# A change to a kernel

A Trainium2 kernel in Tile for eight cores. Each change is traced through the code before it is run; then its result is given, and at the end why.

## The inputs

From the reference program:

~~~python
kernel_name = 'mk_macaron_d2_jaxref_r4_cdb059'
~~~

The reference program's inputs, by name, type and shape, before any split over the cores:

~~~text
L0_attn_emb: bfloat16 [8, 512, 256]
L0_attn_W1: bfloat16 [256, 256]
L0_attn_W2: bfloat16 [256, 256]
L0_attn_W3: bfloat16 [256, 256]
L0_attn_Wo: bfloat16 [256, 256]
L0_ffn_gate_w: bfloat16 [2, 256]
L0_ffn_w1: bfloat16 [2, 256, 1024]
L0_ffn_b1: bfloat16 [2, 1024]
L0_ffn_w2: bfloat16 [2, 1024, 256]
L0_ffn_b2: bfloat16 [2, 256]
L0_ffn_sw1: bfloat16 [256, 1024]
L0_ffn_sb1: bfloat16 [1024]
L0_ffn_sw2: bfloat16 [1024, 256]
L0_ffn_sb2: bfloat16 [256]
L1_attn_Wq: bfloat16 [256, 1024]
L1_attn_Wk: bfloat16 [256, 256]
L1_attn_Wv: bfloat16 [256, 256]
L1_attn_Wo: bfloat16 [1024, 256]
L1_ffn_w_gate: bfloat16 [704, 256]
L1_ffn_w_up: bfloat16 [704, 256]
L1_ffn_w_down: bfloat16 [256, 704]
~~~

## The kernel

This version passes the check below.

~~~python
import math
import numpy as np
import ml_dtypes
import concourse.bass as bass
import concourse.tile as tile
from concourse import mybir
BF = mybir.dt.bfloat16
F32 = mybir.dt.float32
U16 = mybir.dt.uint16
U32 = mybir.dt.uint32
I32 = mybir.dt.int32
ALU = mybir.AluOpType
ACTF = mybir.ActivationFunctionType
AX = mybir.AxisListType
ALL = ("core_a", "core_b", "hbm")
def input_shard_spec():
    return {
        "L0_attn_emb": (ALL, None, None),
        "L1_ffn_w_down": (ALL, None),
    }
def _consts():
    ident = np.eye(128, dtype=np.float32)
    r0 = np.zeros((128, 128), np.float32)
    for i in range(0, 128, 2):
        r0[i + 1, i] = -1.0
        r0[i, i + 1] = 1.0
    r1 = np.zeros((128, 128), np.float32)
    for h in range(0, 128, 64):
        for i in range(32):
            r1[h + i + 32, h + i] = -1.0
            r1[h + i, h + i + 32] = 1.0
    mats = np.concatenate([ident, r0, r1], axis=1).astype(ml_dtypes.bfloat16)
    inv0 = (1.0 / 10000.0 ** (np.arange(0, 32, 2, dtype=np.float32) / np.float32(32))).astype(np.float32)
    t0 = (np.arange(64)[None, :] * 8 + np.arange(8)[:, None]).astype(np.float32)
    f0 = np.repeat(inv0, 2)[:, None, None] * t0[None]
    f0 = np.tile(f0.reshape(32, 512), (4, 1)).astype(np.float32)
    inv1 = (1.0 / 10000.0 ** (np.arange(0, 64, 2, dtype=np.float32) / np.float32(64))).astype(np.float32)
    f1 = np.concatenate([inv1, inv1])[:, None] * np.arange(512, dtype=np.float32)[None]
    f1 = np.tile(f1, (2, 1)).astype(np.float32)
    tabs = np.concatenate([np.cos(f0), np.sin(f0), np.cos(f1), np.sin(f1)], axis=1).astype(ml_dtypes.bfloat16)
    return mats, tabs
class K:
    pass
def kernel(tc: tile.TileContext, ins: dict, outs: list) -> None:
    nc = tc.nc
    from contextlib import ExitStack
    with ExitStack() as ctx:
        _build(ctx, tc, nc, ins, outs)
def _build(ctx, tc, nc, ins, outs):
    P = 128
    out = outs[0]
    cst = ctx.enter_context(tc.tile_pool(name="cst", bufs=1))
    wk = ctx.enter_context(tc.tile_pool(name="wk", bufs=2))
    sm = ctx.enter_context(tc.tile_pool(name="sm", bufs=4))
    ps = ctx.enter_context(tc.psum_pool(name="ps", bufs=1))
    phase = {"first": True}
    SLOTS = {
        "hp": (0, 1, 3),
        "ac": (3, 1, 1),
        "sb": (4, 1, 4),
        "hq": (0, 1, 3),
        "ad": (3, 1, 1),
        "se": (0, 2, 1),
        "st": (0, 2, 2),
        "fc": (0, 1, 2),
        "fd": (2, 1, 2),
        "sf": (0, 1, 2),
        "pr": (2, 1, 2),
        "acc": (4, 1, 2),
        "fa": (4, 1, 2),
        "fb": (6, 1, 2),
    }
    def bank(tag, shape=(512,), dtype=F32):
        b, _, n = SLOTS[tag]
        return ps.tile([P, *shape], dtype, name=tag, tag=tag, bufs=n, offset=b * 2048)
    def acc(tag="acc"):
        return bank("sb" if phase["first"] else tag)
    def trp(cols, tag="acc"):
        return bank("sb" if phase["first"] else tag, (cols * 2 // 2,), BF)
    mats_np, tabs_np = _consts()
    mats_d = nc.inline_tensor(mats_np, name="c_mats")
    tabs_d = nc.inline_tensor(tabs_np, name="c_tabs")
    pid = nc.sync.partition_id()
    blk = tc.block(schedule_with_timeline_sim=True)
    blk.__enter__()
    xb16 = cst.tile([P, 4, 256], BF, name="xb16")
    xv = ins["L0_attn_emb"][0, :, :].rearrange("(t p) e -> p t e", p=P)
    nc.sync.dma_start(xb16[:, 0:2, :], xv[:, 0:2, :])
    gw = cst.tile([P, 2, 256], BF, name="gw")
    nc.scalar.dma_start(gw[:], ins["L0_ffn_gate_w"][:, :].partition_broadcast(P))
    mats = cst.tile([P, 384], BF, name="mats")
    nc.scalar.dma_start(mats[:], mats_d[:, :])
    ident = mats[:, 0:128]
    nc.sync.dma_start(xb16[:, 2:4, :], xv[:, 2:4, :])
    bias_r = cst.tile([24, 128], BF, name="bias_r")
    nc.scalar.dma_start(bias_r[0:16, :], ins["L0_ffn_b1"][:, :].rearrange("e (j p) -> (e j) p", p=P))
    nc.scalar.dma_start(bias_r[16:24, :], ins["L0_ffn_sb1"][:].rearrange("(j p) -> j p", p=P))
    b2r = cst.tile([3, 256], BF, name="b2r")
    nc.scalar.dma_start(b2r[0:2, :], ins["L0_ffn_b2"][:, :])
    nc.scalar.dma_start(b2r[2:3, :], ins["L0_ffn_sb2"][:].rearrange("(o n) -> o n", o=1))
    w1 = []
    w2 = []
    for e in range(3):
        a = cst.tile([P, 2, 1024], BF, name=f"w1_{e}")
        b = cst.tile([P, 8, 256], BF, name=f"w2_{e}")
        src1 = ins["L0_ffn_sw1"][:, :] if e == 2 else ins["L0_ffn_w1"][e, :, :]
        src2 = ins["L0_ffn_sw2"][:, :] if e == 2 else ins["L0_ffn_w2"][e, :, :]
        w1.append((a, src1))
        w2.append((b, src2))
    for e in (2, 0, 1):
        nc.sync.dma_start(w1[e][0][:], w1[e][1].rearrange("(k p) n -> p k n", p=P))
        nc.sync.dma_start(w2[e][0][:], w2[e][1].rearrange("(j p) n -> p j n", p=P))
    w1 = [a for a, _ in w1]
    w2 = [a for a, _ in w2]
    gu_raw = cst.tile([88, 2, 256], BF, name="gu_raw")
    for i, nm in enumerate(("L1_ffn_w_gate", "L1_ffn_w_up")):
        v = ins[nm][:, :].rearrange("(b j) k -> j b k", j=16)
        for jj in range(2):
            nc.sync.dma_start(
                gu_raw[jj * 44 : (jj + 1) * 44, i, :], v[bass.ds(pid * 2 + jj, 1), :, :].rearrange("o b k -> (o b) k")
            )
    dn_raw = cst.tile([32, 704], BF, name="dn_raw")
    nc.sync.dma_start(dn_raw[:], ins["L1_ffn_w_down"][:, :])
    tabs = cst.tile([P, 4, 512], BF, name="tabs")
    nc.sync.dma_start(tabs[:], tabs_d[:, :].rearrange("p (a f) -> p a f", a=4))
    wa_raw = cst.tile([P, 4, 2, 256], BF, name="wa_raw", tag="every", bufs=2)
    for i, nm in enumerate(("L0_attn_W1", "L0_attn_W2", "L0_attn_W3", "L0_attn_Wo")):
        nc.sync.dma_start(wa_raw[:, i, :, :], ins[nm][:, :].rearrange("(m p) e -> p m e", p=P))
    wq_raw = cst.tile([P, 2, 1024], BF, name="wq_raw", tag="every", bufs=2)
    nc.sync.dma_start(wq_raw[:], ins["L1_attn_Wq"][:, :].rearrange("(k p) n -> p k n", p=P))
    wkv = cst.tile([P, 2, 2, 256], BF, name="wkv")
    nc.sync.dma_start(wkv[:, :, 0, :], ins["L1_attn_Wk"][:, :].rearrange("(k p) n -> p k n", p=P))
    nc.sync.dma_start(wkv[:, :, 1, :], ins["L1_attn_Wv"][:, :].rearrange("(k p) n -> p k n", p=P))
    wo1 = cst.tile([P, 8, 256], BF, name="wo1")
    nc.sync.dma_start(wo1[:], ins["L1_attn_Wo"][:, :].rearrange("(c p) n -> p c n", p=P))
    X = [cst.tile([P, 256], F32, name=f"X{t}") for t in range(4)]
    mhalf = cst.tile([P, 2], F32, name="mhalf")
    nc.gpsimd.memset(mhalf[:], -0.5)
    ones = cst.tile([P, 128], BF, name="ones")
    nc.vector.memset(ones[:], 1.0)
    gd = cst.tile([P, 256], F32, name="gd")
    nc.vector.tensor_sub(gd[:], gw[:, 1, :], gw[:, 0, :])
    bt = trp(32)
    nc.tensor.transpose(bt[:, 0:24], bias_r[:], ident[0:24, 0:24])
    bias = cst.tile([P, 24], F32, name="bias")
    nc.vector.tensor_copy(bias[:], bt[:, 0:24])
    wq = cst.tile([P, 2, 1024], BF, name="wq")
    wo_pm = cst.tile([P, 2, 256], BF, name="wo_pm")
    def ln_stats(src):
        st = sm.tile([P, 6], F32, name="st")
        nc.vector.bn_stats(st[:], src)
        mv = sm.tile([P, 2], F32, name="mv")
        nc.vector.bn_aggr(mv[:], st[:])
        ve = sm.tile([P, 1], F32, name="ve")
        nc.gpsimd.tensor_scalar(ve[:], mv[:, 1:2], 1e-5, None, ALU.add)
        rs = sm.tile([P, 1], F32, name="rs")
        nc.gpsimd.tensor_tensor(rs[:], ve[:], mhalf[:, 0:1], ALU.pow)
        return mv, rs
    def normed(src, dst, mv, rs, act=False):
        if act:
            nb = sm.tile([P, 1], F32, name="nb")
            nc.vector.scalar_tensor_tensor(nb[:], mv[:, 0:1], -1.0, rs[:], ALU.mult, ALU.mult)
            nc.scalar.activation(dst, src, ACTF.Identity, bias=nb[:], scale=rs[:])
            return
        nc.vector.tensor_scalar(dst, src, mv[:, 0:1], rs[:], ALU.subtract, ALU.mult)
    flip = [0]
    def evac(dst, src):
        flip[0] ^= 1
        if flip[0]:
            nc.vector.tensor_copy(dst, src)
        else:
            nc.scalar.copy(dst, src)
    den = cst.tile([P, 96], F32, name="den")
    flags = cst.tile([P, 8, 2], BF, name="flags")
    def guard_send():
        lo = sm.tile([P, 96], BF, name="lo", bufs=1)
        nc.gpsimd.tensor_scalar(lo[:], den[:], 1e-30, None, ALU.is_le)
        hi = sm.tile([P, 96], BF, name="hi", bufs=1)
        nc.gpsimd.tensor_scalar(hi[:], den[:], 1e30, None, ALU.is_lt)
        bad = sm.tile([P, 96], BF, name="bad", bufs=1)
        nc.gpsimd.tensor_tensor(bad[:], hi[:], lo[:], ALU.subtract)
        a = acc()
        nc.tensor.matmul(a[:, 0:96], lhsT=ones[:], rhs=bad[:], start=True, stop=True)
        low = sm.tile([P, 1], F32, name="low", bufs=1)
        nc.vector.tensor_reduce(low[:], a[:, 0:96], axis=AX.X, op=ALU.min)
        fl = sm.tile([P, 2], BF, name="fl", bufs=1)
        nc.vector.tensor_scalar(fl[:], low[:].to_broadcast([P, 2]), -1.0, 128.0, ALU.mult, ALU.add)
        with tc.collective(replica_groups=[list(range(8))], shared_outs=[flags[:]], sems=1) as cc:
            (recv,) = cc.sems
            inc = cc.remote_dma_broadcast_einops(flags[:], fl[:], remote_sem=recv, repeat="R p f -> S p R f")
            cc.wait_inc(recv, inc, acquire=[flags[:]])
    def guard_value():
        m = sm.tile([1, 1], I32, name="anybad", bufs=1)
        nc.vector.tensor_reduce(m[:], flags[0:1, :, :], axis=AX.XY, op=ALU.max)
        return nc.values_load(m[0:1, 0:1], min_val=0, max_val=128)
    def true_max_exp(dst, lhsT, rhs, scale):
        sp = acc("sb" if phase["first"] else "sf")
        w = 512 // len(rhs)
        for i, r in enumerate(rhs):
            nc.tensor.matmul(sp[:, w * i : w * i + w], lhsT=lhsT, rhs=r, start=True, stop=True)
        mx = sm.tile([P, 1], F32, name="mx")
        nc.vector.tensor_reduce(mx[:], sp[:], axis=AX.X, op=ALU.max)
        nm = sm.tile([P, 1], F32, name="nm")
        nc.vector.tensor_scalar(nm[:], mx[:], -scale, None, ALU.mult)
        e = wk.tile([P, 512], BF, name="esafe", tag="A")
        nc.scalar.activation(e[:], sp[:], ACTF.Exp, bias=nm[:], scale=scale)
        tp = trp(512)
        for kt in range(4):
            nc.tensor.transpose(tp[:, kt * 128 : (kt + 1) * 128], e[:, kt * 128 : (kt + 1) * 128], ident)
        nc.scalar.copy(dst, tp[:].rearrange("p (k q) -> p k q", k=4))
    def ffn0_prep(tiles, hold, first):
        nt = len(tiles)
        xTs = wk.tile([P, 2, nt * 128], BF, name=f"xTs{nt}")
        xTe = wk.tile([P, 2, 2, nt * 128], BF, name=f"xTe{nt}")
        hold.append((xTe, xTs))
        src = [xb16[:, t, :] if first else X[t][:] for t in tiles]
        lns = [ln_stats(s) for s in src]
        yield "D", 0.45 * nt, 1.1
        xns = []
        for q in range(nt):
            mv, rs = lns[q]
            xn = wk.tile([P, 3, 256], BF, name="xn3", bufs=3)
            normed(src[q], xn[:, 2, :], mv, rs)
            xns.append(xn)
            tp = trp(256, "hq")
            for k in range(2):
                nc.tensor.transpose(tp[:, k * 128 : (k + 1) * 128], xn[:, 2, k * 128 : (k + 1) * 128], ident)
            nc.scalar.copy(xTs[:, :, q * 128 : (q + 1) * 128], tp[:].rearrange("p (k t) -> p k t", k=2))
            yield "D", 0.35, 0.1
        for q in range(nt):
            mv, rs = lns[q]
            xn = xns[q]
            junk = wk.tile([P, 256], F32, name="junk", bufs=1)
            g = sm.tile([P, 1], F32, name="g")
            nc.vector.scalar_tensor_tensor(
                junk[:], src[q], mv[:, 0:1], gd[:], ALU.subtract, ALU.mult, accum_out=g[:]
            )
            m1 = sm.tile([P, 1], F32, name="m1")
            nc.vector.tensor_scalar(m1[:], g[:], 0.0, None, ALU.is_gt)
            nc.vector.tensor_scalar(xn[:, 1, :], xn[:, 2, :], m1[:], None, ALU.mult)
            nc.vector.tensor_sub(xn[:, 0, :], xn[:, 2, :], xn[:, 1, :])
            yield "D", 0.9, 0.2
            tp = trp(512, "hq")
            for e in range(2):
                for k in range(2):
                    nc.tensor.transpose(
                        tp[:, (e * 2 + k) * 128 : (e * 2 + k + 1) * 128], xn[:, e, k * 128 : (k + 1) * 128], ident
                    )
            nc.vector.tensor_copy(
                xTe[:, :, :, q * 128 : (q + 1) * 128], tp[:].rearrange("p (e k t) -> p e k t", e=2, k=2)
            )
            yield "D", 0.35, 0.1
    def ffn0_main(tiles, hold, first, dve):
        xTe, xTs = hold[0]
        nt = len(tiles)
        ac = bank("ac" if phase["first"] else "ad")
        nc.tensor.matmul(
            ac[:, 0 : nt * 256],
            lhsT=ones[0:3, :],
            rhs=b2r[:, :].unsqueeze(1).to_broadcast([3, nt, 256]),
            start=True,
            stop=False,
        )
        todo = []
        def second(item):
            n, e, j, hT = item
            for q in range(nt):
                nc.tensor.matmul(
                    ac[:, q * 256 : (q + 1) * 256],
                    lhsT=hT[:, q * 128 : (q + 1) * 128],
                    rhs=w2[e][:, j, :],
                    start=False,
                    stop=(n == 23 and q == nt - 1),
                )
        w = nt * 128
        for n in range(24):
            e, j = (2, 0, 1)[n // 8], n % 8
            hp = bank("hp" if phase["first"] else "hq")
            for k in range(2):
                nc.tensor.matmul(
                    hp[:, 0:w],
                    lhsT=w1[e][:, k, j * 128 : (j + 1) * 128],
                    rhs=xTs[:, k, :] if e == 2 else xTe[:, e, k, :],
                    start=(k == 0),
                    stop=(k == 1),
                )
            hT = wk.tile([P, w], BF, name=f"hT{nt}", bufs=6)
            bc = bias[:, e * 8 + j : e * 8 + j + 1]
            if n % dve != dve - 1:
                nc.scalar.activation(hT[:], hp[:, 0:w], ACTF.Relu, bias=bc)
            else:
                nc.vector.tensor_scalar(hT[:], hp[:, 0:w], bc, 0.0, ALU.add, ALU.max)
            todo.append((n, e, j, hT))
            if len(todo) > (3 if nt == 2 else 5):
                second(todo.pop(0))
            yield "P", 0.27 * nt, 0.0
        while todo:
            second(todo.pop(0))
        yield "P", 0.5, 0.4
        for q in range(nt):
            t = tiles[q]
            src = xb16[:, t, :] if first else X[t][:]
            nc.vector.scalar_tensor_tensor(X[t][:], ac[:, q * 256 : (q + 1) * 256], 0.5, src, ALU.mult, ALU.add)
        yield "D", 0.35 * nt, 0.15
    waT = cst.tile([P, 3, 2, 256], BF, name="waT")
    woT = cst.tile([P, 2, 256], BF, name="woT")
    def attn0_weights():
        for m in range(2):
            nc.gpsimd.tensor_copy(
                wo_pm[:, m, :].rearrange("p (q s) -> p q s", q=8),
                wa_raw[:, 3, m, :].rearrange("p (s q) -> p q s", q=8),
            )
        for k in range(2):
            for cp in range(2):
                nc.gpsimd.tensor_copy(
                    wq[:, k, cp * 512 : (cp + 1) * 512].rearrange("p (g e d) -> p g e d", g=4, e=2),
                    wq_raw[:, k, cp * 512 : (cp + 1) * 512].rearrange("p (e g d) -> p g e d", e=2, g=4),
                )
        for i in range(3):
            tp = trp(512, "acc")
            for m in range(2):
                for k in range(2):
                    nc.tensor.transpose(
                        tp[:, k * 256 + m * 128 : k * 256 + (m + 1) * 128],
                        wa_raw[:, i, m, k * 128 : (k + 1) * 128],
                        ident,
                    )
            evac(waT[:, i, :, :], tp[:].rearrange("p (k n) -> p k n", k=2))
            yield 2.0
        tp = trp(512, "acc")
        for m in range(2):
            for kc in range(2):
                nc.tensor.transpose(
                    tp[:, kc * 256 + m * 128 : kc * 256 + (m + 1) * 128],
                    wo_pm[:, m, kc * 128 : (kc + 1) * 128],
                    ident,
                )
        evac(woT[:], tp[:].rearrange("p (k n) -> p k n", k=2))
        yield 0.5
    o0 = cst.tile([P, 4, 256], BF, name="o0")
    def attn0(t, safe=False):
        xT = wk.tile([P, 2, 128], BF, name="xTa")
        mv, rs = ln_stats(X[t][:])
        yield "D", 0.45, 1.1
        xn = wk.tile([P, 256], BF, name="xn1")
        normed(X[t][:], xn[:], mv, rs)
        tp = trp(256)
        for k in range(2):
            nc.tensor.transpose(tp[:, k * 128 : (k + 1) * 128], xn[:, k * 128 : (k + 1) * 128], ident)
        nc.vector.tensor_copy(xT[:], tp[:].rearrange("p (k t) -> p k t", k=2))
        yield "D", 0.6, 0.6
        qk = acc()
        for pb in range(8):
            for k in range(2):
                for w in range(2):
                    for g in range(2):
                        r = 32 * (2 * w + g)
                        nc.tensor.matmul(
                            qk[r : r + 32, pb * 64 : (pb + 1) * 64],
                            lhsT=waT[:, w, k, pb * 32 : (pb + 1) * 32],
                            rhs=xT[:, k, g * 64 : (g + 1) * 64],
                            start=(k == 0),
                            stop=(k == 1),
                            tile_position=(0, r),
                        )
        qkb = wk.tile([P, 512], BF, name="qkb", tag="qkb", bufs=2)
        nc.scalar.copy(qkb[:], qk[:])
        A = wk.tile([P, 512], BF, name="A0", tag="A")
        B = wk.tile([P, 512], BF, name="B0", tag="B")
        nc.vector.tensor_mul(A[:], qkb[:], tabs[:, 0, :])
        nc.vector.tensor_mul(B[:], qkb[:], tabs[:, 1, :])
        yield "P", 0.9, 0.6
        yield "D", 0.7, 0.2
        vp = acc()
        for g in range(2):
            for o in range(2):
                for k in range(2):
                    nc.tensor.matmul(
                        vp[64 * o : 64 * o + 64, g * 128 : (g + 1) * 128],
                        lhsT=xT[:, k, g * 64 : (g + 1) * 64],
                        rhs=waT[:, 2, k, :].rearrange("p (kt o d) -> p o kt d", o=2, d=32)[:, o, :, :],
                        start=(k == 0),
                        stop=(k == 1),
                    )
        v0 = wk.tile([P, 2, 4, 33], BF, name="v0")
        nc.gpsimd.memset(v0[:], 1.0)
        nc.vector.tensor_copy(v0[:, :, :, 0:32], vp[:, 0:256].rearrange("p (g kt d) -> p g kt d", g=2, kt=4))
        yield "P", 0.3, 0.0
        rp = [acc("sb"), acc("sb")]
        for w in range(2):
            m = slice(64 * w, 64 * w + 64)
            nc.tensor.matmul(rp[w][0:64, :], lhsT=ident[:, m], rhs=A[:], start=True, stop=False)
            nc.tensor.matmul(
                rp[w][0:64, :], lhsT=mats[:, 128 + 64 * w : 192 + 64 * w], rhs=B[:], start=False, stop=True
            )
        qkT = wk.tile([64, 2, 512], BF, name="qkT0", bufs=2)
        nc.scalar.copy(
            qkT[:, 0, :].rearrange("p (u b s) -> p b u s", u=2, b=8),
            rp[0][0:64, :].rearrange("p (b u s) -> p b u s", b=8, u=2),
        )
        nc.vector.tensor_copy(qkT[:, 1, :], rp[1][0:64, :])
        yield "P", 1.3, 0.2
        yield "D", 0.9, 0.1
        ex = wk.tile([P, 4, 2, 512], BF, name="ex", tag="ex", bufs=3)
        for g in range(2 if safe else 0):
            for c in range(4):
                true_max_exp(
                    ex[:, :, g, c * 128 : (c + 1) * 128],
                    qkT[32 * g : 32 * g + 32, 0, c * 128 : (c + 1) * 128],
                    [qkT[32 * g : 32 * g + 32, 1, 256 * i : 256 * i + 256] for i in range(2)],
                    1.0 / math.sqrt(8.0),
                )
        for kt in range(0 if safe else 4):
            for g in range(2):
                sp = acc("sb")
                nc.tensor.matmul(
                    sp[:],
                    lhsT=qkT[32 * g : 32 * g + 32, 1, kt * 128 : (kt + 1) * 128],
                    rhs=qkT[32 * g : 32 * g + 32, 0, :],
                    start=True,
                    stop=True,
                )
                nc.scalar.activation(ex[:, kt, g, :], sp[:], ACTF.Exp, scale=1.0 / math.sqrt(8.0))
                yield "A", 0.5, 0.0
        yield 0.3
        ac = acc()
        for g in range(2):
            for c in range(4):
                for kt in range(4):
                    nc.tensor.matmul(
                        ac[:, (c * 2 + g) * 33 : (c * 2 + g + 1) * 33],
                        lhsT=ex[:, kt, g, c * 128 : (c + 1) * 128],
                        rhs=v0[:, g, kt, :],
                        start=(kt == 0),
                        stop=(kt == 3),
                    )
        a = ac[:, 0:264].rearrange("p (c g d) -> p c g d", c=4, g=2)
        rd = den[:, t * 8 : t * 8 + 8].rearrange("p (c g d) -> p c g d", c=4, d=1)
        nc.vector.reciprocal(rd, a[:, :, :, 32:33])
        nc.vector.tensor_mul(
            o0[:, :, t * 64 : t * 64 + 64].rearrange("p c (g d) -> p c g d", g=2),
            a[:, :, :, 0:32],
            rd.to_broadcast([P, 4, 2, 32]),
        )
        yield "P", 0.9, 0.2
        yield "D", 0.5, 0.2
    def attn0_out(u):
        for st in range(2):
            t = u * 2 + st
            f = acc()
            for kc in range(2):
                nc.tensor.matmul(
                    f[:, 0:256],
                    lhsT=woT[:, kc, st * 128 : (st + 1) * 128],
                    rhs=o0[:, u * 2 + kc, :],
                    start=(kc == 0),
                    stop=(kc == 1),
                )
            nc.vector.tensor_add(X[t][:], X[t][:], f[:, 0:256])
        yield 1.0
    def quant_w(dst, src, rows, nb):
        n = nb * 16
        am = sm.tile([P, 44], F32, name="am_w", bufs=2)
        nc.vector.tensor_reduce(am[0:rows, 0:nb], src, axis=AX.X, op=ALU.max, apply_absolute_value=True)
        sc = sm.tile([P, 44], F32, name="sc_w", bufs=2)
        nc.vector.tensor_scalar(sc[0:rows, 0:nb], am[0:rows, 0:nb], 1.0 / 6.0, 1e-12, ALU.mult, ALU.max)
        iv = sm.tile([P, 44], F32, name="iv_w", bufs=2)
        nc.vector.reciprocal(iv[0:rows, 0:nb], sc[0:rows, 0:nb])
        nc.vector.tensor_scalar(iv[0:rows, 0:nb], iv[0:rows, 0:nb], 1.0 - 2.0**-22, None, ALU.mult)
        v = wk.tile([P, 704], F32, name="v_w", bufs=1)
        C = wk.tile([P, 704], F32, name="C_w", bufs=1)
        vv = v[0:rows, 0:n].rearrange("p (b j) -> p b j", j=16)
        cv = C[0:rows, 0:n].rearrange("p (b j) -> p b j", j=16)
        nc.vector.tensor_mul(vv, src, iv[0:rows, 0:nb].unsqueeze(2).to_broadcast([rows, nb, 16]))
        nc.vector.tensor_scalar(
            C[0:rows, 0:n].bitcast(U32), v[0:rows, 0:n].bitcast(U32), 0x7F800000, 0x00400000, ALU.bitwise_and, ALU.bitwise_or
        )
        nc.vector.tensor_scalar(C[0:rows, 0:n], C[0:rows, 0:n], 2.0**22, 1.5 * 2.0**22, ALU.mult, ALU.max)
        nc.vector.tensor_add(v[0:rows, 0:n], v[0:rows, 0:n], C[0:rows, 0:n])
        nc.vector.tensor_sub(v[0:rows, 0:n], v[0:rows, 0:n], C[0:rows, 0:n])
        nc.vector.tensor_mul(dst, vv, sc[0:rows, 0:nb].unsqueeze(2).to_broadcast([rows, nb, 16]))
        yield 3.0
    def quant_a(dst, src, nb, floor=1e-12):
        n = nb * 16
        am = sm.tile([P, 44], F32, name="am")
        nc.vector.tensor_reduce(
            am[:, 0:nb], src.rearrange("p j b -> p b j"), axis=AX.X, op=ALU.max, apply_absolute_value=True
        )
        w = n / 1600
        yield "D", 0.06 + 1.7 * w, 0.13
        sc = sm.tile([P, 44], F32, name="sc")
        nc.vector.tensor_scalar(sc[:, 0:nb], am[:, 0:nb], 1.0 / 6.0, floor, ALU.mult, ALU.max)
        i16 = sm.tile([P, 44], BF, name="i16")
        with nc.allow_low_precision("bf16 reciprocal of the block scale"):
            nc.vector.reciprocal(i16[:, 0:nb], sc[:, 0:nb])
        s16 = sm.tile([P, 44], BF, name="s16")
        nc.gpsimd.tensor_copy(s16[:, 0:nb], sc[:, 0:nb])
        yield "D", 0.2 + 0.5 * w, 0.1
        v = wk.tile([P, 704], BF, name="v_a")
        C = wk.tile([P, 704], BF, name="C_a")
        r = wk.tile([P, 704], BF, name="r_a")
        def jb(x):
            return x[:, 0:n].rearrange("p (j b) -> p j b", j=16)
        def bc(x):
            return x[:, 0:nb].unsqueeze(1).to_broadcast([P, 16, nb])
        nc.vector.tensor_mul(jb(v), src, bc(i16))
        yield "D", 0.06 + 0.86 * w, 0.12
        nc.vector.tensor_scalar(C[:, 0:n].bitcast(U16), v[:, 0:n].bitcast(U16), 0x7F80, 0x0040, ALU.bitwise_and, ALU.bitwise_or)
        yield "D", 0.06 + 0.44 * w, 0.12
        nc.vector.tensor_scalar(C[:, 0:n], C[:, 0:n], 64.0, 96.0, ALU.mult, ALU.max)
        yield "D", 0.06 + 0.44 * w, 0.12
        nc.vector.tensor_add(r[:, 0:n], v[:, 0:n], C[:, 0:n])
        yield "D", 0.06 + 0.86 * w, 0.12
        nc.vector.tensor_sub(r[:, 0:n], r[:, 0:n], C[:, 0:n])
        yield "D", 0.06 + 0.86 * w, 0.12
        nc.vector.tensor_mul(dst, jb(r), bc(s16))
        yield "D", 0.06 + 0.86 * w, 0.2
    NG = 544
    mine = cst.tile([P, NG], BF, name="mine")
    G = cst.tile([P, 8, NG], BF, name="G")
    def fp4_weights():
        nc.gpsimd.memset(mine[:], 0.0)
        guq = cst.tile([88, 2, 256], BF, name="guq")
        for i in range(2):
            yield from quant_w(
                guq[:, i, :].rearrange("p (j b) -> p b j", j=16),
                gu_raw[:, i, :].rearrange("p (b j) -> p b j", j=16),
                88,
                16,
            )
        dnq = cst.tile([32, 704], BF, name="dnq")
        yield from quant_w(
            dnq[:, :].rearrange("p (j b) -> p b j", j=16),
            dn_raw[:, :].rearrange("p (b j) -> p b j", j=16),
            32,
            44,
        )
        tp = trp(544, "acc")
        for i in range(2):
            for k in range(2):
                o = i * 176 + k * 88
                nc.tensor.transpose(tp[:, o : o + 88], guq[:, i, k * 128 : (k + 1) * 128], ident[0:88, 0:88])
        for c in range(6):
            o = 352 + c * 32
            f = min(c * 128, 576)
            nc.tensor.transpose(tp[:, o : o + 32], dnq[:, f : f + 128], ident[0:32, 0:32])
        nc.vector.tensor_copy(mine[:, 0:512], tp[:, 0:512])
        nc.vector.tensor_copy(mine[64:128, 512:544], tp[64:128, 512:544])
        with tc.collective(replica_groups=[list(range(8))], shared_outs=[G[:]], sems=1) as cc:
            (recv,) = cc.sems
            inc = cc.remote_dma_broadcast_einops(G[:], mine[:], remote_sem=recv, repeat="R p f -> S p R f")
            cc.wait_inc(recv, inc, acquire=[G[:]])
        yield 1.0
    def ffn1(t, dst, fa, act=True, gate=None, silu=False):
        mv, rs = ln_stats(X[t][:])
        yield "D", 0.45, 1.1
        xn = wk.tile([P, 256], BF, name="xn4", tag="xn1")
        normed(
            X[t][:].rearrange("p (b j) -> p b j", j=16), xn[:].rearrange("p (j b) -> p b j", j=16), mv, rs, act
        )
        yield "A" if act else "D", 0.45, 0.2
        xq = wk.tile([P, 256], BF, name="xq")
        yield from quant_a(xq[:].rearrange("p (j b) -> p j b", j=16), xn[:].rearrange("p (j b) -> p j b", j=16), 16)
        while gate is not None and gate not in done:
            yield 0.2
        tp = trp(256, fa)
        for k in range(2):
            nc.tensor.transpose(tp[:, k * 128 : (k + 1) * 128], xq[:, k * 128 : (k + 1) * 128], ident)
        xqT = wk.tile([P, 2, 128], BF, name="xqT")
        nc.scalar.copy(xqT[:], tp[:].rearrange("p (k t) -> p k t", k=2))
        yield "P", 0.2, 0.2
        yield "A", 0.3, 0.1
        h = wk.tile([P, 2, 352], BF, name="h1")
        def gate_up(hv, i):
            a = acc(fa)
            for k in range(2):
                nc.tensor.matmul(
                    a[:, 0:352],
                    lhsT=xqT[:, k, :],
                    rhs=G[:, hv * 4 : hv * 4 + 4, i * 176 + k * 88 : i * 176 + (k + 1) * 88],
                    start=(k == 0),
                    stop=(k == 1),
                )
            return a
        for hv in range(2):
            ga = gate_up(hv, 0)
            ua = gate_up(hv, 1)
            yield "P", 1.0, 0.1
            th = wk.tile([P, 352], BF, name="th")
            if silu:
                nc.scalar.activation(th[:], ga[:, 0:352], ACTF.Silu)
            else:
                nc.scalar.activation(th[:], ga[:, 0:352], ACTF.Tanh, scale=0.5)
            if act:
                ub = wk.tile([P, 352], BF, name="ub")
                nc.scalar.copy(ub[:], ua[:, 0:352])
            yield "A", 0.7 if act else 0.35, 0.2
            s = th
            if not silu:
                s = wk.tile([P, 352], BF, name="sg")
                nc.vector.scalar_tensor_tensor(s[:], th[:], 1.0, ga[:, 0:352], ALU.add, ALU.mult)
                yield "D", 0.43, 0.1
            nc.vector.tensor_mul(h[:, hv, :], s[:], ub[:] if act else ua[:, 0:352])
            yield "D", 0.25 if act else 0.43, 0.1
        yield 0.05
        hq = wk.tile([P, 704], BF, name="hq")
        yield from quant_a(hq[:].rearrange("p (j b) -> p j b", j=16), h[:].rearrange("p a (j b) -> p (a j) b", j=8), 44, 1e-12 if silu else 2e-12)
        tp = trp(768, fa)
        for c in range(6):
            f = min(c * 128, 576)
            nc.tensor.transpose(tp[:, c * 128 : (c + 1) * 128], hq[:, f : f + 128], ident)
        hT = wk.tile([P, 6, 128], BF, name="hqT")
        nc.scalar.copy(hT[:], tp[:].rearrange("p (c t) -> p c t", c=6))
        yield "P", 0.6, 0.2
        yield "A", 0.7, 0.2
        a = acc(fa)
        for c in range(6):
            nc.tensor.matmul(
                a[:, 0:256],
                lhsT=hT[:, c, :],
                rhs=G[:, :, 352 + c * 32 : 352 + (c + 1) * 32],
                start=(c == 0),
                stop=(c == 5),
            )
        yield "P", 1.0, 0.2
        nc.vector.scalar_tensor_tensor(dst, a[:, 0:256], 0.5 if silu else 0.25, X[t][:], ALU.mult, ALU.add)
        yield "D", 0.35, 0.15
    qTt = [cst.tile([P, 8, 128], BF, name=f"qT{t}") for t in range(4)]
    kTt = [cst.tile([P, 2, 128], BF, name=f"kT{t}") for t in range(4)]
    v1t = [cst.tile([P, 4, 65], BF, name=f"v1_{t}") for t in range(4)]
    xT1t = [None] * 4
    PRE = ("pr", "pr", "fa", "fb")
    def rotate1(t, dst, A, B, n, copy):
        rp = acc(PRE[t])
        nc.tensor.matmul(rp[:, 0 : n * 128], lhsT=ident, rhs=A, start=True, stop=False)
        nc.tensor.matmul(rp[:, 0 : n * 128], lhsT=mats[:, 256:384], rhs=B, start=False, stop=True)
        copy(dst, rp[:, 0 : n * 128].rearrange("p (m t) -> p m t", m=n))
    def attn1_keys(t):
        copy = nc.scalar.copy if t < 2 else nc.vector.tensor_copy
        eng = "A" if t < 2 else "D"
        nc.gpsimd.memset(v1t[t][:], 1.0)
        xT1 = xT1t[t] = wk.tile([P, 2, 128], BF, name="xT1", bufs=4)
        ts = slice(t * 128, t * 128 + 128)
        mv, rs = ln_stats(X[t][:])
        yield "D", 0.45, 1.2
        xn = wk.tile([P, 256], BF, name="xn1")
        normed(X[t][:], xn[:], mv, rs, t < 2)
        tp = trp(256, PRE[t])
        for k in range(2):
            nc.tensor.transpose(tp[:, k * 128 : (k + 1) * 128], xn[:, k * 128 : (k + 1) * 128], ident)
        copy(xT1[:], tp[:].rearrange("p (k t) -> p k t", k=2))
        yield eng, 0.5, 0.4
        yield eng, 0.3, 0.2
        kp = acc(PRE[t])
        for m in range(2):
            for k in range(2):
                nc.tensor.matmul(
                    kp[:, m * 128 : (m + 1) * 128],
                    lhsT=wkv[:, k, 0, m * 128 : (m + 1) * 128],
                    rhs=xT1[:, k, :],
                    start=(k == 0),
                    stop=(k == 1),
                )
        kb = wk.tile([P, 2, 128], BF, name="kb")
        copy(kb[:], kp[:, 0:256].rearrange("p (m t) -> p m t", m=2))
        kA = wk.tile([P, 2, 128], BF, name="kA")
        kB = wk.tile([P, 2, 128], BF, name="kB")
        nc.vector.tensor_mul(kA[:], kb[:], tabs[:, 2, ts].unsqueeze(1).to_broadcast([P, 2, 128]))
        nc.vector.tensor_mul(kB[:], kb[:], tabs[:, 3, ts].unsqueeze(1).to_broadcast([P, 2, 128]))
        yield "P", 0.5, 0.1
        yield eng, 0.3, 0.1
        yield "D", 0.4, 0.1
        rotate1(t, kTt[t][:], kA[:], kB[:], 2, copy)
        yield "P", 0.3, 0.1
        vp = acc(PRE[t])
        for k in range(2):
            nc.tensor.matmul(vp[:, 0:256], lhsT=xT1[:, k, :], rhs=wkv[:, k, 1, :], start=(k == 0), stop=(k == 1))
        copy(v1t[t][:, :, 0:64], vp[:, 0:256].rearrange("p (c d) -> p c d", c=4))
        yield eng, 0.6, 0.1
    def attn1_queries(t):
        copy = nc.scalar.copy if t < 2 else nc.vector.tensor_copy
        xT1 = xT1t[t]
        ts = slice(t * 128, t * 128 + 128)
        qb = wk.tile([P, 8, 128], BF, name="qb", tag="qb", bufs=1)
        for h in range(0, 8, 4):
            qp = acc(PRE[t])
            qv = qp[:].rearrange("p (m t) -> p m t", m=4)
            for m in range(4):
                for k in range(2):
                    nc.tensor.matmul(
                        qv[:, m, :],
                        lhsT=wq[:, k, (h + m) * 128 : (h + m + 1) * 128],
                        rhs=xT1[:, k, :],
                        start=(k == 0),
                        stop=(k == 1),
                    )
            nc.scalar.copy(qb[:, h : h + 4, :], qv)
            yield "P", 1.0, 0.0
        A = wk.tile([P, 8, 128], BF, name="A1", tag="A")
        B = wk.tile([P, 8, 128], BF, name="B1", tag="B")
        yield "A", 1.0, 0.2
        for h in range(0, 8, 4):
            nc.vector.tensor_mul(
                A[:, h : h + 4, :], qb[:, h : h + 4, :], tabs[:, 2, ts].unsqueeze(1).to_broadcast([P, 4, 128])
            )
            nc.vector.tensor_mul(
                B[:, h : h + 4, :], qb[:, h : h + 4, :], tabs[:, 3, ts].unsqueeze(1).to_broadcast([P, 4, 128])
            )
        yield "D", 1.35, 0.1
        for h in range(0, 8, 4):
            rotate1(t, qTt[t][:, h : h + 4, :], A[:, h : h + 4, :], B[:, h : h + 4, :], 4, copy)
        yield "P", 1.0, 0.1
        yield "A" if t < 2 else "D", 1.0, 0.1
    def attn1(qts, ready, safe=False):
        o = {}
        def av(unit, e):
            qt, cp, ex = unit
            if cp == 0 and e == 0:
                o[qt] = wk.tile([P, 1024], BF, name="o1")
            c = 2 * cp + e
            ac = acc()
            for g in range(4):
                for kt in range(4):
                    nc.tensor.matmul(
                        ac[:, g * 65 : (g + 1) * 65],
                        lhsT=ex[:, kt, e, g * 128 : (g + 1) * 128],
                        rhs=v1t[kt][:, c, :],
                        start=(kt == 0),
                        stop=(kt == 3),
                    )
            a = ac[:, 0:260].rearrange("p (g d) -> p g d", g=4)
            s0 = 32 + qt * 16 + c * 4
            rd = den[:, s0 : s0 + 4].unsqueeze(2)
            nc.vector.reciprocal(rd, a[:, :, 64:65])
            nc.vector.tensor_mul(
                o[qt][:, c * 256 : (c + 1) * 256].rearrange("p (g d) -> p g d", g=4),
                a[:, :, 0:64],
                rd.to_broadcast([P, 4, 64]),
            )
        def finish(qt):
            tp = trp(1024)
            for c in range(8):
                nc.tensor.transpose(tp[:, c * 128 : (c + 1) * 128], o[qt][:, c * 128 : (c + 1) * 128], ident)
            oT = wk.tile([P, 8, 128], BF, name="oT", bufs=1)
            (nc.vector.tensor_copy if qt < 2 else nc.scalar.copy)(oT[:], tp[:].rearrange("p (c t) -> p c t", c=8))
            yield "P", 0.5, 0.1
            yield "D", 0.6, 0.1
            f = acc()
            for c in range(8):
                nc.tensor.matmul(f[:, 0:256], lhsT=oT[:, c, :], rhs=wo1[:, c, :], start=(c == 0), stop=(c == 7))
            nc.vector.tensor_add(X[qt][:], X[qt][:], f[:, 0:256])
            ready.add(("attn1", qt))
        def score(unit, kt, st="st"):
            qt, cp, ex = unit
            sp = bank(st, (2, 512))
            for e in range(2):
                nc.tensor.matmul(
                    sp[:, e, :],
                    lhsT=kTt[kt][64 * e : 64 * e + 64, cp, :],
                    rhs=qTt[qt][64 * e : 64 * e + 64, cp * 4 : cp * 4 + 4, :],
                    start=True,
                    stop=True,
                )
            nc.scalar.activation(ex[:, kt, :, :], sp[:], ACTF.Exp, scale=0.125)
        def new(qt, cp):
            return (qt, cp, wk.tile([P, 4, 2, 512], BF, name="ex1", tag="ex", bufs=3))
        early = {}
        if not safe:
            for qt, cp, need in ((0, 0, "k0"), (0, 1, "k0"), (1, 0, "k1")):
                early[qt, cp] = None
            for upto in range(3):
                while f"k{upto}" not in ready or (upto < 2 and f"r{upto}" not in ready):
                    yield 0.2
                for u in early:
                    if u[0] > upto:
                        continue
                    if early[u] is None:
                        early[u] = new(*u)
                        kts = range(upto + 1)
                    else:
                        kts = [upto]
                    for kt in kts:
                        score(early[u], kt, "st" if "r1" in ready else "se")
                        yield "A", 0.9, 0.0
            while "k3" not in ready:
                yield 0.2
        yield "ahead", 4.0
        prev = None
        for qt in qts:
            for cp in range(2):
                while not safe and f"r{qt}" not in ready:
                    yield 0.2
                unit = early.get((qt, cp)) or new(qt, cp)
                if safe:
                    for e in range(2):
                        for g in range(4):
                            true_max_exp(
                                unit[2][:, :, e, g * 128 : (g + 1) * 128],
                                qTt[qt][64 * e : 64 * e + 64, cp * 4 + g, :],
                                [kTt[i][64 * e : 64 * e + 64, cp, :] for i in range(4)],
                                0.125,
                            )
                for kt in range(4):
                    if not safe and not ((qt, cp) in early and kt < 3):
                        score(unit, kt)
                        yield "A", 0.9, 0.0
                if prev is not None:
                    for e in range(2):
                        av(prev, e)
                        yield "P", 0.8, 0.0
                if prev is not None and prev[1] == 1:
                    yield from finish(prev[0])
                prev = unit
        ready.add("scores")
        av(prev, 0)
        av(prev, 1)
        yield "P", 1.6, 0.3
        yield from finish(prev[0])
        yield "P", 1.0, 0.1
        yield "D", 0.4, 0.1
    done = set()
    def run(*gens):
        live = [[0.0, i, g[1] if isinstance(g, tuple) else g] for i, g in enumerate(gens)]
        ahead = [g[0] if isinstance(g, tuple) else 0.0 for g in gens]
        free = {}
        while live:
            it = min(live, key=lambda x: (x[0] - ahead[x[1]], x[1]))
            try:
                step = next(it[2])
            except StopIteration:
                live.remove(it)
                continue
            if isinstance(step, tuple) and step[0] == "ahead":
                ahead[it[1]] = step[1]
                continue
            if isinstance(step, tuple):
                it[0] = free[step[0]] = max(it[0], free.get(step[0], 0.0)) + step[1]
                step = step[2]
            it[0] += step
    def chain(*gens):
        for g in gens:
            yield from g
    def task(name, gen, *after):
        while not all(a in done for a in after):
            yield 0.2
        yield from gen
        done.add(name)
    def send(t):
        every = cst.tile([P, 8, 256], BF, name="every", tag="every", bufs=2)
        with tc.collective(replica_groups=[list(range(8))], shared_outs=[every[:]], sems=1) as cc:
            (recv,) = cc.sems
            inc = cc.remote_dma_broadcast_einops(every[:], Y[t][:], remote_sem=recv, repeat="R p f -> S p R f")
            cc.wait_inc(recv, inc, acquire=[every[:]])
        nc.sync.dma_start(out[:, t * 128 : (t + 1) * 128, :].rearrange("r p f -> p r f"), every[:])
        yield 0.5
    Y = [cst.tile([P, 256], BF, name=f"Y{t}") for t in range(4)]
    def lazy(f, *a):
        yield from f(*a)
    def once(f):
        f()
        yield 0.5
    def network():
        ca = [[0, 1], [2, 3]]
        cb = [[0], [1], [2], [3]]
        ha = [[] for _ in ca]
        hb = [[] for _ in cb]
        tasks = []
        for i, c in enumerate(ca):
            tasks.append(task(f"p{i}", ffn0_prep(c, ha[i], True), *([f"p{i - 1}"] if i else [])))
        for i, c in enumerate(ca):
            tasks.append(
                task(f"f{i}", lazy(ffn0_main, c, ha[i], True, 2 if i else 4), f"p{i}", *([f"f{i - 1}"] if i else []))
            )
        tasks.append(task("wa", attn0_weights(), "p1"))
        tasks.append(task("wf", fp4_weights(), "f1"))
        for t in range(4):
            tasks.append(task(f"a{t}", attn0(t), f"f{t // 2}", "wa"))
        tasks.append(task("u0", attn0_out(0), "a0", "a1", "a2", "a3"))
        tasks.append(task("u1", attn0_out(1), "u0"))
        run(*tasks)
        tasks = []
        phase["first"] = False
        for i, c in enumerate(cb):
            after = ["u0" if c[0] < 2 else "u1"] + ([f"g{i - 2}"] if i > 1 else [])
            tasks.append((1.0, task(f"q{i}", ffn0_prep(c, hb[i], False), *after)))
        for i, c in enumerate(cb):
            after = [f"q{i}"] + ([f"g{i - 1}"] if i else [])
            tasks.append((1.0, task(f"g{i}", lazy(ffn0_main, c, hb[i], False, 4), *after)))
        for t in range(4):
            tasks.append(((0.4, 0.3, 0.8, 1.2)[t], task(f"h{t}", ffn1(t, X[t][:], ("fa", "fb")[t % 2], silu=False), f"g{[0,1,2,3][t]}")))
        for t in range(4):
            tasks.append(((-0.2, -0.2, 0.2, 1.2)[t], task(f"k{t}", attn1_keys(t), f"h{t}")))
        for t in range(4):
            tasks.append((-0.5 if t < 2 else -1.2, task(f"r{t}", lazy(attn1_queries, t), f"k{t}")))
        tasks.append((-1.0, task("at", attn1(range(4), done), "k0")))
        for t in range(4):
            tasks.append(task(f"y{t}", ffn1(t, Y[t][:], ("fb", "fb", "fc", "fd")[t], t > 0, "scores" if t > 0 else None, t > 0), ("attn1", t)))
            if t == 3:
                tasks.append(task("gs", once(guard_send), "s2"))
            tasks.append(task(f"s{t}", send(t), f"y{t}", *(["gs"] if t == 3 else [])))
        run(*tasks)
    network()
    blk.__exit__(None, None, None)
    anybad = guard_value()
    with tc.If(anybad != 0):
        hold = [[], [], [], []]
        halves = ([0, 1], [2, 3])
        phase["first"] = True
        for i, c in enumerate(halves):
            run(chain(ffn0_prep(c, hold[i], True), lazy(ffn0_main, c, hold[i], True, 2)))
        run(chain(*[attn0(t, True) for t in range(4)], attn0_out(0), attn0_out(1)))
        phase["first"] = False
        for i, c in enumerate(halves):
            run(chain(ffn0_prep(c, hold[2 + i], False), lazy(ffn0_main, c, hold[2 + i], False, 2)))
        run(chain(*[ffn1(t, X[t][:], "fa") for t in range(4)], *[lazy(f, t) for t in range(4) for f in (attn1_keys, attn1_queries)]))
        for t in range(4):
            run(chain(attn1([t], set(), True), ffn1(t, Y[t][:], "fb"), send(t)))
~~~

## The check

Each version is built for the chip and then run in the instruction-level simulator with its race detector on. The run must end, and the outputs must be finite and agree with the reference within bounds. A version can fail by a data race, a semaphore race, a deadlock, NaN or inf, wrong values, a read of memory that it has not written, or a refusal by the build. The simulator fills memory that was never written with NaN and refuses most reads of bytes that still belong to an earlier tile. Tile gives a tile its slot at its first write; tiles of one tag take their slots in the order in which the code first writes them, while other ready work may be reordered; a deadlock over slots is found when the kernel is built.

## Change 1, to the kernel above

~~~diff
--- before.py
+++ after.py
@@ -868,9 +868,8 @@
         for i, c in enumerate(ca):
             tasks.append(task(f"p{i}", ffn0_prep(c, ha[i], True), *([f"p{i - 1}"] if i else [])))
         for i, c in enumerate(ca):
-            tasks.append(
-                task(f"f{i}", lazy(ffn0_main, c, ha[i], True, 2 if i else 4), f"p{i}", *([f"f{i - 1}"] if i else []))
-            )
+            f = task(f"f{i}", lazy(ffn0_main, c, ha[i], True, 2 if i else 4), f"p{i}", *([f"f{i - 1}"] if i else []))
+            tasks.append((6.0, f))
         tasks.append(task("wa", attn0_weights(), "p1"))
         tasks.append(task("wf", fp4_weights(), "f1"))
         for t in range(4):
~~~

### Trace

1. The diff has one hunk, in `network()`. Tasks `f0` and `f1` of the first `run` become `(6.0, f)`. No shape, bank, semaphore or operand changes. `run` reads the tuple as `ahead`, so only the order in which code is issued moves. That order feeds the PSUM tag `sb` (banks 4 to 7, four slots) and the `wk` tags `xTa`, `v0`, `qkT0` (two slots) and `ex` (three).

2. Could a reader be issued before its producer? `task` still polls `while not all(a in done for a in after)`: `f1` waits for `p1` and `f0`, `a2`/`a3` for `f1` and `wa`, `u0` for all four. Data order is kept, which closes this.

3. What does 6.0 do to the clocks? The key is `x[0] - ahead`, and a polling task adds 0.2. `f0` therefore polls until its clock is 6 above the others. `p0` ends near 6.0, so `f0` starts at key about 6.1, clock 12.1. After 24 steps of 0.54, 0.9 and the D step it ends near key 20.9, and `free["D"]` is left near 26.8. `wa` ends near 18.9.

4. Next, `a0` and `a1` near 21.0. Their first D step takes `max(it[0], free...)`, so they jump to 28.3 and 28.8. `f1` runs on from key 21.0 meanwhile. `a0` issues `qk` near 29.5, meets `free["P"]` near 35.5 and goes to about 37.0; `a1` goes to 38.4. `f1` finishes near key 37.5, leaving `free["D"]` near 43.4 and `free["P"]` near 42.3.

5. So `a0` issues `vp` near 44.3 and `rp` near 44.6; `a1` issues them near 45.9 and 46.2. `a2` and `a3` start at 37.6, and D lifts them to 45.6 and 46.1. The four attentions are now bunched.

6. Is `xTa` a cycle with its two slots? The `vp` of `a0` is issued near 44.3, before `a2` writes `xTa` near 45.6, and that of `a1` near 45.9, before `a3` writes it near 46.1. It closes.

7. Scores: `a0` begins near 47.3 and `a1` near 48.8, sharing clock A. `a0` issues its scores 7 and 8 near 51.3 and 52.3; then `yield 0.3` puts its `ac` near 53.6. `a1` has issued only about four of eight by 52. On the other side, `a2` issues `vp` near 49.9 and `rp` near 50.2; `a3` issues `vp` near 50.8 and `rp` near 51.8.

8. Does that order fit the slots? Issue order in `sb`: `vp` of `a2`, its two `rp`, the last scores of `a0` with some of `a1`, `vp` of `a3`, its two `rp`, then remaining scores of `a1`, then `ac` of `a0`. The `vp` of `a2` is drained into `v0`, whose two slots belong to `a0` and `a1` until their `ac` matmuls read them: `rhs=v0[:, g, kt, :]`. It stays held. The `rp` of `a2` is drained into `qkT0`; that slot frees after score 8 of `a0`, which still finds the fourth `sb` slot. Those two drain.

9. Then `vp` of `a3` is held as well (`v0`), and both `rp` of `a3` are held, since the next `qkT0` slot belongs to `a1`, whose scores 5 to 8 are still to come. Held: `vp` of `a2`, `vp` of `a3`, two `rp` of `a3`: four of four. The scores of `a1` and `ac` of `a0` need later slots of the same tag. Each side waits for the other; reordering other ready work cannot help, because first writes within a tag keep code order.

10. How firm is the margin? `rp` of `a3` precedes `ac` of `a0` by about 1.8, more than polling granularity of 0.2. Without the offset, `a0`'s scores would run near 29 to 36 while `f1` still shares P until near 41, so `a2` would start after them; this agrees with the passing code.

11. Other tags: in this first `run`, `hp` and `ac` are used only by `f0` then `f1`, in sequence. The one `sb` tile of `fp4_weights` is issued near 46.6 and copied at once. Neither adds a fault.

12. Forecast: a cycle over the slots of `sb`, `v0` and `qkT0`, found when the kernel is built. The remaining doubt is the hand-kept clock, since an earlier `ac` of `a0` would dissolve it.

Verdict before the run: it deadlocks (chance of passing: 14 in 100).

### Result

The version deadlocked.

~~~text
concourse.bass_interp.DeadlockException: Deadlock detected!
Tile v0_1164 (needed by I-1165, InstMemset from kernel.py::386) is waiting for a slot of tag 'v0' (without tag= or offset=, a tile's tag is its name) of pool 'wk' (bufs=2); all of that tag's slots are held by v0_927, v0_954.
Tile ad_1645 (needed by I-1646, InstMatmult from kernel.py::257) is waiting for a slot of tag 'ad' (without tag= or offset=, a tile's tag is its name) of pool 'ps' (bufs=1); all of that tag's slots are held by ad_1482.
Tile qkT0_1173 (needed by I-1174, InstTensorCopy from kernel.py::397) is waiting for a slot of tag 'qkT0' (without tag= or offset=, a tile's tag is its name) of pool 'wk' (bufs=2); all of that tag's slots are held by qkT0_936, qkT0_969.
Tile sb_1194 (needed by I-1195, InstMatmult from kernel.py::416) is waiting for a slot of tag 'sb' (without tag= or offset=, a tile's tag is its name) of pool 'ps' (bufs=4); all of that tag's slots are held by sb_1155, sb_1167, sb_1168, sb_1182.
If the tiles on a line above must be live at the same time, raise bufs= for their tag or give some of them another tag.
If tiles on the same bytes must be live at the same time, give one of them other bytes, for example with offset= or a larger ring window.
Core 0, ins I-1166, InstTensorCopy from kernel.py::387 deadlocked waiting for instruction I-1165, InstMemset from kernel.py::386 to complete in instruction I-1166
Core 0, ins I-1192, InstMemset from kernel.py::386 deadlocked waiting for instruction I-1165, InstMemset from kernel.py::386 to start in instruction I-1192
Core 0, ins I-1193, InstTensorCopy from kernel.py::387 deadlocked waiting for instruction I-1192, InstMemset from kernel.py::386 to complete in instruction I-1193
Core 0, ins I-1196, InstActivation from kernel.py::423 deadlocked waiting for instruction I-1195, InstMatmult from kernel.py::416 to complete in instruction I-1196
[cut]
~~~

## Why change 1 failed

Another version passed the same check. Against the failing version:

~~~diff
--- before.py
+++ after.py
@@ -382,7 +382,7 @@
                         start=(k == 0),
                         stop=(k == 1),
                     )
-        v0 = wk.tile([P, 2, 4, 33], BF, name="v0")
+        v0 = wk.tile([P, 2, 4, 33], BF, name="v0", bufs=4)
         nc.gpsimd.memset(v0[:], 1.0)
         nc.vector.tensor_copy(v0[:, :, :, 0:32], vp[:, 0:256].rearrange("p (g kt d) -> p g kt d", g=2, kt=4))
         yield "P", 0.3, 0.0
@@ -393,7 +393,7 @@
             nc.tensor.matmul(
                 rp[w][0:64, :], lhsT=mats[:, 128 + 64 * w : 192 + 64 * w], rhs=B[:], start=False, stop=True
             )
-        qkT = wk.tile([64, 2, 512], BF, name="qkT0", bufs=2)
+        qkT = wk.tile([64, 2, 512], BF, name="qkT0", bufs=4)
         nc.scalar.copy(
             qkT[:, 0, :].rearrange("p (u b s) -> p b u s", u=2, b=8),
             rp[0][0:64, :].rearrange("p (b u s) -> p b u s", b=8, u=2),
~~~

The build stopped on a cycle over the slots of `sb`, `v0` and `qkT0`. The 6.0 lead let `f1` run ahead of the attentions, so `a2` and `a3` issue their early stages before `a0` and `a1` have finished their scores.

By id order, the four `sb` slots are held by the `vp` of `a2` (`sb_1155`), its two `rp` (`sb_1167`, `sb_1168`) and the `vp` of `a3` (`sb_1182`). The `vp` tiles drain into `v0`, whose two slots (`v0_927`, `v0_954`) stay with the first two attentions until `rhs=v0[:, g, kt, :]` is read. The `rp` pair drains into `qkT0`, whose two slots (`qkT0_936`, `qkT0_969`) stay until all eight scores have read them.

The next score tile, `sb_1194`, needs an `sb` slot, and first writes of one tag keep code order. So the scores wait for the drains and the drains wait for the scores. The stalled `ad_1645` is likely downstream.

The repair's `bufs=4` on `v0` and on `qkT0` gives each of the four attentions its own tile, so every `vp` and `rp` can be evacuated. That cures the cycle. In the passing kernel the same lines were likely protected by issue order. The rule is Tile's slot rule, stated in the check and shown by the message.

On a chip. The build stops while the instructions are being ordered, so no program exists and nothing reaches a chip.

The trace in hindsight. The forecast was right, and the three tags were right, but the holders were partly wrong. Step 9 decided it.

Step 8 is false in "which still finds the fourth `sb` slot. Those two drain": `qkT0_936` is still held, and `sb_1167` and `sb_1168`, the `rp` of `a2`, are undrained. `sb_1182` took the fourth slot before the last score of `a0`, so the issue order in step 8, which puts "the last scores of `a0`" ahead of the `vp` of `a3`, is false too.

Step 9 is false in "two `rp` of `a3`": the pair held is that of `a2`. The score at `sb_1194` directly follows the `v0` writes of `a3` (I-1192, I-1193), before any `rp` of `a3`.

Step 10 therefore measured the wrong margin: "`rp` of `a3` precedes `ac` of `a0`" is not what closes the cycle. The result settles the doubt in step 12.

To carry over. When a change to the issue order lets later attentions start sooner, list the tiles in code order for each shared tag, and check whether a PSUM tile waiting to be copied into a two-slot buffer takes a slot that the readers of that buffer still need.
